# A change to a kernel

A Trainium2 kernel in raw Bass. Each change is traced through the code before it is run; then its result is given, and at the end why.

## The inputs

The reference program's inputs, by name, type and shape:

~~~text
x: float32 [3125, 256]
src: int32 [53125]
dst: int32 [53125]
L0_gnn_W1: float32 [256, 256]
L0_gnn_b1: float32 [256]
L0_gnn_W2: float32 [256, 256]
L0_gnn_b2: float32 [256]
L0_ffn_Wr: float32 [256, 8]
L0_ffn_br: float32 [8]
L0_ffn_ln_g: float32 [8, 256]
L0_ffn_ln_b: float32 [8, 256]
L0_ffn_W1: float32 [8, 256, 1024]
L0_ffn_b1: float32 [8, 1024]
L0_ffn_W2: float32 [8, 1024, 256]
L0_ffn_b2: float32 [8, 256]
L1_gnn_W: float32 [8, 256, 32]
L1_gnn_a: float32 [8, 160]
L1_ffn_gate_w: float32 [256, 16]
L1_ffn_gate_b: float32 [16]
L1_ffn_w1: float32 [16, 256, 512]
L1_ffn_b1: float32 [16, 512]
L1_ffn_w2: float32 [16, 512, 256]
L1_ffn_b2: float32 [16, 256]
L1_ffn_gamma: float32 [256]
L1_ffn_beta: float32 [256]
~~~

## The kernel

This version passes the check below. Parts that the changes do not touch are left out, as marked.

~~~python
import concourse.bass as bass
from concourse import mybir
from contextlib import ExitStack
F32 = mybir.dt.float32
BF16 = mybir.dt.bfloat16
FP16 = mybir.dt.float16
I32 = mybir.dt.int32
ALU = mybir.AluOpType
ACT = mybir.ActivationFunctionType
AX = mybir.AxisListType.X
P = 128
N, D, E = 3125, 256, 53125
KD = D // P
NT = -(-N // P)
TAIL = N - (NT - 1) * P
NR = NT * P
BINS = NT + 1
# ... lines 18 to 20 left out
SLOTS = 2 * HALF
# ... lines 22 to 24 left out
QP = -(-Q // 16) * 16
# ... lines 26 to 29 left out
HROW = D + HEADS
# ... lines 31 to 33 left out
DEPTH = 4
PIECE = 13
# ... lines 36 to 45 left out
class Names:
# ... lines 47 to 51 left out
    def __exit__(self, *error):
        if self.sems and error[0] is None:
# ... lines 54 to 65 left out
    def sem(self, name):
        self.sems.append(self.ctx.enter_context(self.nc.semaphore(f"{self.stage}_{name}")))
        return self.sems[-1]
# ... lines 69 to 75 left out
def tile_of(x, t):
    return x[:, bass.ds(t, 1), :].rearrange("p t d -> p (t d)")
# ... lines 78 to 81 left out
class Norm:
    GROUP = 5
    MINE = 3
    def __init__(self, m, tag):
        self.stats = m.sb(f"{tag}_stats", [P, NT, 6])
        self.mean = m.sb(f"{tag}_mean", [P, NT])
# ... lines 88 to 91 left out
        self.scale = m.sb(f"{tag}_scale", [P, NT])
# ... lines 93 to 95 left out
        self.scaled = m.sem(f"{tag}_scaled")
    def over_tiles(self, eng, first, last, step):
        with eng.Fori(0, NT // self.GROUP) as i:
            for j in range(first, last):
                op = step(self.GROUP * i + j)
        return op
    def count(self, nc, x, t):
        return nc.vector.bn_stats(self.stats[:, bass.ds(t, 1), :].rearrange("p t s -> p (t s)"), tile_of(x, t))
# ... lines 104 to 114 left out
    def scales(self, nc, ve):
        nc.vector.reciprocal(self.scale[:, :], self.root[:, :])
        ve.drain()
        nc.vector.scalar_tensor_tensor(self.shift[:, :], self.mean[:, :], -1.0, self.scale[:, :], ALU.mult, ALU.mult).then_inc(self.scaled, 1)
    def moments(self, nc, ve):
        self.variance(nc, ve)
        ve.wait_ge(self.rooted, 1)
        self.scales(nc, ve)
    def vector(self, nc, ve, x, z, done):
        self.over_tiles(ve, 0, self.GROUP, lambda t: self.count(nc, x, t))
        ve.drain()
        self.moments(nc, ve)
        self.over_tiles(ve, 0, self.MINE, lambda t: nc.vector.tensor_scalar(
            tile_of(z, t), tile_of(x, t), self.mean[:, bass.ds(t, 1)], self.scale[:, bass.ds(t, 1)], ALU.subtract, ALU.mult))
        ve.drain().then_inc(done, 1)
    def root_of_var(self, nc, act):
        act.wait_ge(self.var_ready, 1)
        nc.scalar.activation(self.root[:, :], self.var[:, :], ACT.Sqrt).then_inc(self.rooted, 1)
        act.wait_ge(self.scaled, 1)
        act.sem_inc(self.scaled, 1)
# ... lines 135 to 137 left out
    def scalar(self, nc, act, x, z, done):
        self.root_of_var(nc, act)
        self.over_tiles(act, self.MINE, self.GROUP, lambda t: self.write(nc, x, z, t))
        act.drain().then_inc(done, 1)
def constants(nc, c):
    with Names(nc, "const") as m:
        count = m.sb("count", [P, QP], I32)
# ... lines 145 to 147 left out
        with nc.Block() as block:
            @block.gpsimd
            def _(pool):
                nc.gpsimd.iota(count[:, :], pattern=[[1, QP]], base=0, channel_multiplier=0).then_inc(made, 1)
# ... lines 152 to 183 left out
def sort_edges(nc, c, e, o, a, x, w, low_d):
# ... lines 185 to 190 left out
    with Names(nc, "sort") as m:
        norm = Norm(m, "ln")
# ... lines 193 to 209 left out
        tiles = m.sb("tiles", [P, DEPTH, PIECE * BINS], FP16)
        high = m.sb("high", [P, DEPTH, BINS], FP16)
        rest = m.sb("rest", [P, DEPTH, PIECE * BINS], FP16)
# ... lines 213 to 236 left out
        filled, loaded, low_ready, low_out = m.sem("filled"), m.sem("loaded"), m.sem("low_ready"), m.sem("low_out")
# ... lines 238 to 245 left out
        squared, earlier_ready = m.sem("squared"), m.sem("earlier_ready")
        looked, picked = m.sem("looked"), m.sem("picked")
        end = m.sem("end")
        tick = m.sem("tick")
# ... lines 250 to 252 left out
        with nc.Block() as block:
            @block.sync
            def _(sp):
                sp.wait_ge(filled, 1)
                for rows_i, edges in ((src_rows, src), (dst_rows, dst)):
                    for g in range(3):
                        sp.dma_start(rows_i[:, g, :], edges[g * ROWG * P:(g + 1) * ROWG * P].rearrange("(c e) -> c e", e=P)).then_inc(loaded, 16)
                    sp.dma_start(rows_i[0:full // P, 3, :], edges[3 * ROWG * P:3 * ROWG * P + full // P * P].rearrange("(c e) -> c e", e=P)).then_inc(loaded, 16)
                    sp.dma_start(rows_i[full // P:full // P + 1, 3, 0:full % P], edges[E - full % P:E].rearrange("(c e) -> c e", c=1)).then_inc(loaded, 16)
# ... lines 262 to 286 left out
            def _(act):
                nc.scalar.activation(ident_h[:, :], c["ident"][:, :], ACT.Relu).then_inc(named, 1)
                act.wait_ge(cleared, 1)
                act.wait_ge(loaded, 160)
                load_nodes(act, x, a["x"], x_in)
                def make(n, s):
# ... lines 293 to 295 left out
                    nc.scalar.activation(tiles[:, s, :], in_tile[:, bass.ds(n * PIECE, PIECE), :].rearrange("p c t -> p (c t)"), ACT.Copy).then_inc(tiles_ready, 1)
# ... lines 297 to 304 left out
                    nc.scalar.activation(mine, mine, ACT.Relu, scale=-1.0, bias=c["ones"][:, 0:1]).then_inc(act_ready, 1)
                def keep(n, s):
                    act.wait_ge(counted, DEPTH + n + 1)
                    act.sem_inc(tick, 1)
                    nc.scalar.activation(local[:, bass.ds(n, 1), 1:, :].rearrange("p n c t -> p (n c t)"), ps[s][:, 0:PIECE * BINS], ACT.Copy).then_inc(kept, 1)
# ... lines 310 to 322 left out
                with act.Fori(0, NP // DEPTH) as i:
                    for s in range(DEPTH):
# ... lines 325 to 327 left out
                        nc.scalar.activation(tiles[:, s, :], in_tile[:, bass.ds(n * PIECE, PIECE), :].rearrange("p c t -> p (c t)"), ACT.Copy).then_inc(tiles_ready, 1)
                        for g, (lo, hi) in enumerate(GROUPS):
                            act.wait_ge(squared, NG * n + g + 1)
                            act.sem_inc(tick, 1)
                            nc.scalar.activation(earlier[:, s, lo * P:hi * P], sq[g][:, 0:(hi - lo) * P], ACT.Relu).then_inc(earlier_ready, 1)
                act.wait_ge(norm.var_ready, 1)
                nc.scalar.activation(norm.root[:, :], norm.var[:, :], ACT.Sqrt).then_inc(norm.rooted, 1)
            @block.tensor
            def _(pe):
# ... lines 337 to 357 left out
                def square(n, s):
                    pe.wait_ge(lane_ready, n + 1)
                    for g, (lo, hi) in enumerate(GROUPS):
# ... lines 361 to 367 left out
                        last.then_inc(squared, 1)
# ... lines 369 to 386 left out
                nc.tensor.matmul(ps_x[:, BINS:2 * BINS], c["before"][:, :], total[:, :], start=True, stop=True)
# ... lines 388 to 403 left out
            def _(ve):
# ... lines 405 to 408 left out
                nc.vector.tensor_scalar(later_h[:, :], c["before"][:, :], -1.0, None, ALU.add).then_inc(named, 1)
                ve.wait_ge(loaded, 160)
# ... lines 411 to 531 left out
                nc.vector.tensor_copy(e["tiles"][:, :], tile_i[:, 0:Q])
                ve.wait_ge(norm.rooted, 1)
# ... lines 534 to 546 left out
def place_edges(nc, c, e, o, w, x, y_d, slot_d):
    tile_f, dst_f, pos_q, pos_r, end_q, end_r = o["tile_f"], o["dst_f"], o["pos_q"], o["pos_r"], o["end_q"], o["end_r"]
    with Names(nc, "place") as m:
# ... lines 550 to 567 left out
        z_ready, turn_done, turn_kept, product, used, bias_ready, stored = (
            m.sem(n) for n in ("z_ready", "turn_done", "turn_kept", "product", "used", "bias_ready", "stored"))
        slots_ready, slots_turned, rows_kept, rows_out, end, tick = (
            m.sem(n) for n in ("slots_ready", "slots_turned", "rows_kept", "rows_out", "end", "tick"))
        groups = [(g, min(P, QP - g * P)) for g in range(-(-QP // P))]
        with nc.Block() as block:
            @block.sync
            def _(sp):
                with sp.Fori(0, NT) as t:
                    sp.wait_ge(used, t + 1)
                    sp.dma_start(y_d[bass.ds(t * P, P), :], tile_of(y, t)).then_inc(stored, 16)
# ... lines 579 to 581 left out
                sp.wait_ge(rows_out, 16 * len(groups))
                sp.wait_ge(stored, 16 * NT)
# ... lines 584 to 628 left out
            def _(act):
                def normalize(t, s):
                    nc.scalar.activation(z[:, s, :], tile_of(x, t), ACT.Identity,
                                         bias=w["ln"][:, 1, bass.ds(t, 1)], scale=w["ln"][:, 0, bass.ds(t, 1)]).then_inc(z_ready, 1)
                def keep(t, s):
                    act.wait_ge(turn_done, t + 1)
                    act.sem_inc(tick, 1)
                    nc.scalar.activation(turned[:, s, :], turn_ps[:, 0:D], ACT.Copy).then_inc(turn_kept, 1)
                def store(t, s):
                    act.wait_ge(product, t + 1)
                    act.sem_inc(tick, 1)
                    nc.scalar.activation(tile_of(x, t), out_ps[s][:, 0:D], ACT.Copy)
                    nc.scalar.activation(tile_of(y, t), out_ps[s][:, D:2 * D], ACT.Copy).then_inc(used, 1)
# ... lines 642 to 650 left out
                act.wait_ge(used, NT)
            @block.tensor
            def _(pe):
                def place(k, s):
# ... lines 655 to 657 left out
                def turn(t, s):
# ... lines 659 to 663 left out
                    last.then_inc(turn_done, 1)
                def project(t, s):
                    pe.wait_ge(turn_kept, t + 2)
                    pe.sem_inc(tick, 1)
                    nc.tensor.matmul(out_ps[s][:, 0:D], c["ident"][:, :], tile_of(x, t), start=True, stop=False)
# ... lines 669 to 683 left out
                with pe.Fori(0, NT // 2) as i:
                    for b in range(2):
                        t = 2 * i + b
                        for s in range(PLACES):
                            place(PLACES * t + s, s)
                            if s == 3:
                                turn(t, b)
                            if s == 9:
                                project(t, b)
                for t in range(NT // 2 * 2, EC // PLACES):
                    for s in range(PLACES):
                        place(PLACES * t + s, s)
                        if s == 3 and t < NT:
                            turn(t, 0)
                        if s == 9 and t < NT:
                            project(t, 0)
# ... lines 700 to 704 left out
                for g, n in groups:
                    last = nc.tensor.transpose(ps_x[0:n, g * P:(g + 1) * P], e["slot_src"][:, g * P:g * P + n], c["ident"][:, :])
                last.then_inc(slots_turned, 1)
class Project:
    def __init__(self, m, chunks, width, staged=None):
# ... lines 710 to 713 left out
        self.staged = m.sb("staged", [P, 2, chunks * P]) if staged is None else staged
        self.brought = m.sem("brought")
        self.turn_done, self.copied = m.sem("turn_done"), m.sem("copied")
        self.product, self.used = m.sem("product"), m.sem("used")
        self.tick = m.sem("project_tick")
    def over_tiles(self, eng, step, tiles=NT):
        with eng.Fori(0, tiles // 2) as i:
            for s in range(2):
                step(2 * i + s, s)
        for t in range(tiles // 2 * 2, tiles):
            step(t, t % 2)
    def tensor(self, nc, pe, ident, weight):
        pe.sem_inc(self.product, 2)
        pe.sem_inc(self.turn_done, 2)
        def turn(t, s):
            pe.wait_ge(self.brought, t + 1)
            pe.wait_ge(self.copied, t + 1)
            pe.sem_inc(self.tick, 1)
            for j in range(self.chunks):
                last = nc.tensor.transpose(self.turned_ps[s][:, j * P:(j + 1) * P], self.staged[:, s, j * P:(j + 1) * P], ident)
            last.then_inc(self.turn_done, 1)
        def multiply(t, s):
            pe.wait_ge(self.copied, 2 + t + 1)
            pe.wait_ge(self.used, t + 1)
            pe.sem_inc(self.tick, 1)
            for j in range(self.chunks):
                last = nc.tensor.matmul(self.out_ps[s][:, 0:self.width], self.turned[:, s, j * P:(j + 1) * P], weight(j),
                                        start=(j == 0), stop=(j == self.chunks - 1))
            last.then_inc(self.product, 1)
        def step(t, s):
            turn(t + 1, 1 - s)
            multiply(t, s)
# ... lines 746 to 772 stand in the diff
        bring(t, self.staged[:, s, 0:self.chunks * P]).then_inc(self.brought, 1)
    def pool(self, pool, bring):
        self.over_tiles(pool, lambda t, s: self.fetch(pool, bring, t, s))
    def vector(self, ve, bring, use):
        def fetch(t, s):
            self.fetch(ve, bring, t, s)
        ve.sem_inc(self.used, 2)
        def finish(t, s):
            ve.wait_ge(self.product, 2 + t + 1)
            ve.sem_inc(self.tick, 1)
            use(t, self.out_ps[s][:, 0:self.width]).then_inc(self.used, 1)
        def step(t, s):
            fetch(t + 2, s)
            finish(t, s)
        if bring is None:
            self.over_tiles(ve, finish)
            return
        for t in range(2):
            fetch(t, t)
        self.over_tiles(ve, step, NT - 2)
        for t in range(NT - 2, NT):
            finish(t, t % 2)
class Gather:
    def __init__(self, m, width, parts=(HALF,), rows=None):
        self.parts = parts
        self.rows = m.sb("rows", [P, SLOTS, width]) if rows is None else rows
# ... lines 799 to 803 left out
        self.tick = m.sem("gather_tick")
    def pool(self, nc, pool, e, table):
        turns = Q // SLOTS
        def bring(turn, b):
            nc.gpsimd.tensor_copy(self.index[:, b, :], e["slot_dst"][:, bass.ds(SLOTS * turn, SLOTS)]).then_inc(self.index_ready, 1)
        def gather(turn, b, last):
            starts = [h * HALF + sum(self.parts[:n]) for h in range(2) for n in range(len(self.parts))]
            for n, start in enumerate(starts):
                pool.wait_ge(self.freed, len(starts) * turn + n + 1)
                if n == 0:
                    pool.wait_ge(self.index_ready, turn + 1)
                pool.sem_inc(self.tick, 1)
                for s in range(start, start + self.parts[n % len(self.parts)]):
                    if s == SLOTS - 1 and not last:
                        bring(turn + 1, 1 - b)
                    pool.indirect_dma_start(out=self.rows[s] if isinstance(self.rows, list) else self.rows[:, s, :], out_offset=None, in_=table[:, :],
                                            in_offset=bass.IndirectOffsetOnAxis(ap=self.index[:, b, s:s + 1], axis=0)).then_inc(self.landed[s // 2], 16)
        bring(0, 0)
        with pool.Fori(0, turns // 2 - 1) as i:
            for b in range(2):
                gather(2 * i + b, b, False)
        for turn in range(turns - 2, turns):
            gather(turn, turn % 2, turn == turns - 1)
def tiles_of(nc, engine, e, part, count):
    return nc.values_load_multi_w_load_instructions(e["tiles"][0:1, bass.ds(part * count, count)], engines=[engine], min_val=0, max_val=NT - 1,
                                                    skip_runtime_bounds_check_because="tiles are held under NT when the table is made")[1]
def aggregate(nc, c, e, table, acc, bring, lent):
    banks = HALF // 2
    turns = Q // SLOTS
    with Names(nc, "sum0") as m:
# ... lines 834 to 837 left out
        apart, pick_ready, summed, added, tick = (m.sem(n) for n in ("apart", "pick_ready", "summed", "added", "tick"))
        with nc.Block() as block:
            @block.sync
            def _(sp):
                for n, part in enumerate(bring):
                    sp.wait_ge(summed, SLOTS * (n + 1))
                    part(sp)
# ... lines 845 to 848 left out
            def _(act):
                with act.Fori(0, turns) as i:
                    for h in range(2):
                        act.wait_ge(g.freed, 2 * i + h + 1)
                        act.sem_inc(tick, 1)
                        for s in range(HALF):
                            last = nc.scalar.activation(pick[h][:, s, :], c["count_f"][:, 0:P], ACT.Abs, scale=-1.0,
# ... lines 856 to 859 left out
                        nc.scalar.activation(pick[h], pick[h], ACT.Relu, scale=-1.0, bias=c["ones"][:, 0:1]).then_inc(pick_ready, 1)
# ... lines 861 to 897 left out
def aggregate_saved(nc, c, e, acc, odd, weight, saved_d):
# ... lines 899 to 902 left out
    with Names(nc, "sum1") as m:
        rows_in = m.sb("rows", [P, SLOTS, HROW])
        scaled = m.sb("scaled", [P, SLOTS, HROW])
# ... lines 906 to 908 left out
        apart, pick_ready, chosen, scaled_ready, summed, added, joined, weighed, tick = (
            m.sem(n) for n in ("apart", "pick_ready", "chosen", "scaled_ready", "summed", "added", "joined", "weighed", "tick"))
        count_ps = m.ps("count_ps")
        sums = (acc, odd)
        with nc.Block() as block:
# ... lines 914 to 927 left out
            def _(pool):
                def scale(i, p):
# ... lines 930 to 943 left out
            def _(act):
                def choose(i, f):
# ... lines 946 to 950 left out
                    nc.scalar.activation(scaled[:, f * FOUR:(f + 1) * FOUR, D:HROW],
                                         weight[:, bass.ds(n * FOUR * HEADS, FOUR * HEADS)].rearrange("p (s h) -> p s h", h=HEADS),
                                         ACT.Copy).then_inc(weighed, 1)
                    act.wait_ge(apart, n + 1)
                    act.sem_inc(tick, 1)
                    nc.scalar.activation(pick[:, f, 0:MINE, :], pick[:, f, 0:MINE, :], ACT.Relu, scale=-1.0, bias=c["ones"][:, 0:1]).then_inc(pick_ready, 1)
# ... lines 957 to 964 left out
            def _(pe):
                with pe.Fori(0, turns) as i:
                    for s in range(SLOTS):
                        f = s // FOUR
                        if s % FOUR == 0:
                            pe.wait_ge(pick_ready, 4 * i + f + 1)
                            pe.wait_ge(weighed, 4 * i + f + 1)
# ... lines 972 to 977 left out
                        nc.tensor.matmul(ps[s % banks][:, 0:HROW], pick[:, f, s % FOUR, :], scaled[:, s, :], start=True, stop=True).then_inc(summed, 1)
            @block.vector
            def _(ve):
# ... lines 981 to 1007 left out
                nc.vector.tensor_tensor(acc[:, :], acc[:, :], odd[:, :], ALU.add).then_inc(joined, 1)
                ve.wait_ge(joined, 1)
def route(nc, layer, c, e, a, x, acc, r, w, gate, gate_bias, z_d, again, bring):
# ... lines 1011 to 1014 left out
    with Names(nc, f"route{tag}") as m:
# ... lines 1016 to 1018 left out
        norm = Norm(m, "ln")
# ... lines 1020 to 1057 left out
        loaded, var_again, rooted_again, scales_ready = (m.sem(n) for n in ("loaded", "var_again", "rooted_again", "scales_ready"))
        turn_done, copied, product, weights_summed = (m.sem(n) for n in ("turn_done", "copied", "product", "weights_summed"))
# ... lines 1060 to 1064 left out
        groups = [slice(g, g + 5) for g in range(0, NT, 5)]
        spots = [(k, t) for k in range(TOP) for t in range(NT)]
        with nc.Block() as block:
            @block.sync
            def _(sp):
                sp.dma_start(gate_w[:, :, :], gate.rearrange("(k p) e -> p k e", p=P)).then_inc(loaded, 16)
                sp.dma_start(gate_b[:, :], gate_bias.partition_broadcast(P)).then_inc(loaded, 16)
# ... lines 1072 to 1074 left out
            def _(act):
                def keep(n):
                    act.wait_ge(table_ready, n + 1)
                    nc.scalar.dma_start(rows(z_d, groups[n].start, groups[n].stop), z[:, groups[n], :]).then_inc(kept, 16)
                nc.scalar.activation(again_root[:, 0:1], c["ones"][:, 0:1], ACT.Sqrt)
                for n, tiles in enumerate(PAIRED):
                    act.wait_ge(turn_done, n + 1)
                    if n >= 2:
                        act.wait_ge(product, n - 1)
                    nc.scalar.activation(turned[:, n % 2, 0:len(tiles) * D], turn_ps[n % 2][:, 0:len(tiles) * D], ACT.Copy).then_inc(copied, 1)
                    if n == ROOT_AFTER:
                        act.wait_ge(norm.var_ready, 1)
                        nc.scalar.activation(norm.root[:, :], norm.var[:, :], ACT.Sqrt).then_inc(norm.rooted, 1)
# ... lines 1088 to 1100 left out
                act.wait_ge(kept, 16 * len(groups))
                act.wait_ge(spots_known, 1)
                for k in range(TOP):
                    for n, tiles in enumerate(groups[:SHARE]):
# ... lines 1105 to 1108 left out
                        nc.scalar.activation(lane_hot[:, k, tiles, :], lane_hot[:, k, tiles, :], ACT.Relu, scale=-1.0, bias=c["ones"][:, 0:1]).then_inc(lanes_ready, 1)
            @block.tensor
            def _(pe):
                def turn(n):
# ... lines 1113 to 1116 left out
                    last.then_inc(turn_done, 1)
# ... lines 1118 to 1128 left out
                pe.wait_ge(loaded, 32)
# ... lines 1130 to 1142 left out
                for n, (k, t) in enumerate(spots):
# ... lines 1144 to 1146 left out
                    if t % 5 == 0:
                        if t // 5 < SHARE:
                            pe.wait_ge(lanes_ready, SHARE * k + t // 5 + 1)
                        else:
                            pe.wait_ge(lanes_behind, (len(groups) - SHARE) * k + t // 5 - SHARE + 1)
# ... lines 1152 to 1155 left out
            def _(ve):
# ... lines 1157 to 1174 left out
                ve.wait_ge(norm.rooted, 1)
                norm.scales(nc, ve)
                ve.drain()
                if again:
# ... lines 1179 to 1187 left out
                    nc.vector.tensor_tensor(z_shift[:, :], norm.shift[:, :], again_scale[:, :], ALU.mult).then_inc(scales_ready, 1)
# ... lines 1189 to 1223 left out
                nc.vector.tensor_tensor(first[:, :], best[:, 1, :], best[:, 0, :], ALU.subtract).then_inc(spread, 1)
# ... lines 1225 to 1265 left out
                ve.wait_ge(kept, 16 * len(groups))
# ... lines 1267 to 1312 left out
def experts(nc, layer, c, a, acc, r, w, z_d, ys_d):
    EX, NB, H, tag = layer["experts"], layer["blocks"], layer["hidden"], layer["name"]
    HC = H // P
    scaled = tag == "L0"
    func = ACT.Gelu if scaled else ACT.Relu
    w1_all, w2_sb, b1, b2 = w["first"], w["second"], a[f"{tag}_ffn_b1"], a[f"{tag}_ffn_b2"]
    with Names(nc, f"experts{tag}") as m:
# ... lines 1320 to 1338 left out
        turned, ready, hidden, acted, product, done, tick = (m.sem(n) for n in ("turned", "ready", "hidden", "acted", "product", "done", "tick"))
        loads = 16 * (1 + (2 if scaled else 0))
        with nc.Block() as block:
# ... lines 1342 to 1371 left out
            def _(pe):
                def turn(b, s, place, count):
                    pe.wait_ge(x_in[place], 16 * count)
# ... lines 1375 to 1403 left out
                def step(b, j, count):
                    turn(b + 1, (j + 1) % 2, (j + 1) % FEW, count)
                    hide(b, j % 2)
                    finish(b - 1, (j + 1) % 2)
# ... lines 1408 to 1437 left out
            def _(ve):
                def scale(b, s, lagging):
# ... lines 1440 to 1452 left out
                def shift(b, s, count):
                    ex = ve.value_load(r["owner"][0:1, bass.ds(b, 1)], min_val=0, max_val=EX - 1)
                    ve.wait_ge(product, 2 + b + 1)
                    if count is not None:
                        ve.wait_ge(y_out[s], 16 * count)
# ... lines 1458 to 1476 left out
def combine(nc, layer, r, ys_d, target, after):
    tag = layer["name"]
    with Names(nc, f"combine{tag}") as m:
        ys = m.sb("ys", [P, FEW, TOP, D])
        first, used, end, tick = m.sem("first"), m.sem("used"), m.sem("end"), m.sem("tick")
        landed = [m.sem(f"landed{s}") for s in range(FEW)]
        extra = after(m) if after else None
        with nc.Block() as block:
            @block.sync
            def _(sp):
                if extra:
                    extra.load(sp)
                def fetch(t, s, n):
                    sp.wait_ge(used, t + 1)
# ... lines 1491 to 1496 left out
                if extra:
                    extra.store(sp)
            @block.vector
            def _(ve):
                ve.sem_inc(used, FEW)
# ... lines 1502 to 1506 left out
                def some(t, places, n, turn):
                    tiles = [(t + j, s) for j, s in enumerate(places)]
# ... lines 1509 to 1512 left out
                    for mine, s in tiles:
                        ve.wait_ge(first, mine + 1)
                        ve.sem_inc(tick, 1)
                        add(1, mine, s, n, used)
                    if extra:
                        for mine, s in tiles:
                            ve.wait_ge(used, FEW + mine + 1)
# ... lines 1520 to 1529 left out
            if extra:
                extra.rest(block)
class Finish:
    GROUP = 5
    def __init__(self, nc, m, a, x, z, z_d, out):
        self.nc, self.a, self.x, self.z, self.z_d, self.out = nc, a, x, z, z_d, out
        self.affine = m.sb("affine", [P, 2, D])
        self.norm = Norm(m, "ln")
        self.affine_in, self.started = m.sem("affine_in"), m.sem("started")
        self.loaded, self.normed, self.total, self.stored = m.sem("loaded"), m.sem("normed"), m.sem("total"), m.sem("stored")
        self.groups = [slice(g, g + self.GROUP) for g in range(0, NT, self.GROUP)]
    def before(self, ve):
# ... lines 1542 to 1544 left out
        ve.wait_ge(self.loaded, 16)
        ve.sem_inc(self.started, 1)
    def each(self, t):
        self.norm.count(self.nc, self.z, t)
    def vector(self, ve):
        nc, x, z = self.nc, self.x, self.z
        self.norm.moments(nc, ve)
        for n, tiles in enumerate(self.groups):
            ve.wait_ge(self.normed, n + 1)
            nc.vector.tensor_tensor(z[:, tiles, :], z[:, tiles, :], self.affine[:, 0, :].unsqueeze(1).to_broadcast([P, self.GROUP, D]), ALU.mult)
            ve.drain()
            nc.vector.tensor_tensor(x[:, tiles, :], x[:, tiles, :], z[:, tiles, :], ALU.add).then_inc(self.total, 1)
    def rest(self, block):
        nc, z = self.nc, self.z
        @block.scalar
        def _(act):
            self.norm.root_of_var(nc, act)
            for tiles in self.groups:
                for t in range(tiles.start, tiles.stop):
                    last = self.norm.write(nc, z, z, t)
                last.then_inc(self.normed, 1)
    def load(self, sp):
        for j, name in enumerate(("L1_ffn_gamma", "L1_ffn_beta")):
            sp.dma_start(self.affine[:, j, :], self.a[name].partition_broadcast(P)).then_inc(self.affine_in, 16)
        sp.dma_start(self.z[:, :, :], rows(self.z_d, 0, NT)).then_inc(self.loaded, 16)
    def store(self, sp):
        for n, tiles in enumerate(self.groups):
            sp.wait_ge(self.total, n + 1)
            full = min(tiles.stop, NT - 1)
            sp.dma_start(rows(self.out, tiles.start, full), self.x[:, tiles.start:full, :]).then_inc(self.stored, 16)
        sp.dma_start(self.out[(NT - 1) * P:N, :], self.x[0:TAIL, NT - 1, :]).then_inc(self.stored, 16)
        sp.wait_ge(self.stored, 16 * (len(self.groups) + 1))
def heads(nc, c, a, x, acc, split, h_d, coef):
# ... lines 1578 to 1584 stand in the diff
        att = m.sb("att", [P, HEADS, 5, HD])
        ends = m.sb("ends", [P, 3, D])
        line = m.sb("line", [1, 2, KD, HEADS, HPART])
        row = m.sb("row", [P, NT, WIDTH])
        rest = m.sb("rest", [P, 2, G, D])
        work = m.sb("work", [P, 2, G, D])
        square = m.sb("square", [P, NT, HEADS])
        term = m.sb("term", [P, 3, NT, HEADS])
# ... lines 1593 to 1602 stand in the diff
            @block.sync
            def _(sp):
                sp.dma_start(w[:, :, 0:D], a["L1_gnn_W"].rearrange("(k p) o -> p k o", p=P)).then_inc(loaded, 16)
                sp.dma_start(att[:, :, :, :].rearrange("p h f d -> p (h f d)"), a["L1_gnn_a"].rearrange("h f -> (h f)").partition_broadcast(P)).then_inc(loaded, 16)
                for n, tiles in enumerate(groups):
                    sp.wait_ge(row_ready, n + 1)
                    sp.dma_start(rows(h_d, tiles.start, tiles.stop), row[:, tiles, 0:HROW]).then_inc(stored, 16)
# ... lines 1610 to 1628 stand in the diff
                flat = line[:, :, :, :, :].rearrange("p j f h d -> p (j f h d)")
                for j in range(2 * KD):
                    last = nc.tensor.transpose(coef_ps[:, j:j + 1], flat[:, j * P:(j + 1) * P], c["ident"][0:1, 0:1])
                last.then_inc(turned, 1)
                pe.wait_ge(w_ready, 1)
# ... lines 1634 to 1640 stand in the diff
                nc.vector.tensor_scalar(by_head(ends[:, 2, :]), att[:, :, 4, :], 0.5, None, ALU.mult)
                for j, scale in enumerate((1.0, -0.5)):
                    for f in range(KD):
                        last = nc.vector.tensor_scalar(line[:, j, f, :, :], att[0:1, :, 3 + j, f:HD:KD], scale, None, ALU.mult)
                last.then_inc(line_ready, 1)
                ve.drain()
                for j in range(2):
                    nc.vector.tensor_tensor(scaled[:, j, :, :], w[:, :, 0:D], ends[:, j, :].unsqueeze(1).to_broadcast([P, KD, D]), ALU.mult)
                ve.drain()
                for j in range(2):
                    last = nc.vector.tensor_reduce(w[:, :, D + j * HEADS:D + (j + 1) * HEADS], scaled[:, j, :, :].rearrange("p k (h d) -> p k h d", d=HD), AX, ALU.add)
                last.then_inc(w_ready, 1)
# ... lines 1653 to 1684 stand in the diff
                    nc.vector.tensor_copy(split[:, :, part, D:HROW], term[:, part, :, :])
                    ve.drain()
# ... lines 1687 to 1692 stand in the diff
    PARTS = 3
    WP = PARTS * HEADS
    with Names(nc, "scores") as m:
        g = Gather(m, HROW, parts=(EARLY, HALF - EARLY))
        lanes = m.sb("lanes", [P, 2, HALF * P], FP16)
        minus = m.sb("minus", [P, 2, HALF * P], BF16)
        node = m.sb("node", [P, PAIRS, 2, PARTS, HROW], BF16)
        size = m.sb("size", [P, HP, 2, KD, P])
        joint = m.sb("joint", [P, HP, 2, P])
        ends = m.sb("ends", [P, 2, HALF, HEADS])
        total = m.sb("total", [P, HALF, HEADS])
        centre = m.sb("centre", [P, 1])
        W = QP * HEADS
        NB = W // 512
        IN = 512 // P
        diff_ps = [m.ps(f"diff_ps{s}") for s in range(HP)]
        sum_ps = [m.ps(f"sum_ps{s}") for s in range(2)]
        lanes_in = [m.sem(f"lanes_in{s}") for s in range(2)]
        saved = [[m.sem(f"saved{s}{part}") for part in range(2)] for s in range(2)]
        minus_ready, staged, diffed, absed, sized, joined, reduced, kept, tick = (
            m.sem(n) for n in ("minus_ready", "staged", "diffed", "absed", "sized", "joined", "reduced", "kept", "tick"))
# ... lines 1714 to 1720 left out
        def chunk(row, f):
            return row[:, f:D:KD]
        with nc.Block() as block:
            @block.sync
            def _(sp):
                def spread(half, f):
                    sp.dma_start(lanes[:, f, :], slot_d[bass.ds(half * HALF, HALF), :].rearrange("c e -> (c e)").partition_broadcast(P)).then_inc(lanes_in[f], 16)
# ... lines 1728 to 1750 left out
            def _(pe):
                def differ(i, p):
# ... lines 1753 to 1755 left out
                    pe.wait_ge(staged, PAIRS * i + p + 1)
                    pe.wait_ge(joined, PAIRS * i + p + 1)
                    pe.sem_inc(tick, 1)
                    for j in range(2):
                        s = 2 * p + j
                        for f in range(KD):
                            out = diff_ps[p % HP][:, (KD * j + f) * P:(KD * j + f + 1) * P]
                            nc.tensor.matmul(out, chunk(g.rows[:, s, :], f), c["ident"][:, :], start=True, stop=False, is_transpose=True)
                            for part in range(PARTS):
                                last = nc.tensor.matmul(out, chunk(node[:, p, j, part, :], f), minus[:, s // HALF, s % HALF * P:(s % HALF + 1) * P],
                                                        start=False, stop=(part == PARTS - 1))
                    last.then_inc(diffed, 1)
                def reduce(i, p):
# ... lines 1769 to 1772 left out
                    for j in range(2):
                        s, half = 2 * p + j, p // HP
                        out = sum_ps[half][:, s % HALF * WP:(s % HALF + 1) * WP]
# ... lines 1776 to 1799 left out
            def _(act):
                act.wait_ge(centred, 1)
                for n in range(NB):
                    if n >= HP:
                        act.wait_ge(nodes_turned, n - HP + 1)
                    nc.scalar.activation(by_block(n).rearrange("p (b h g) -> p b h g", h=HEADS, g=GROUPS),
                                         nodes[:, n * IN:(n + 1) * IN, :].unsqueeze(2).to_broadcast([P, IN, HEADS, GROUPS]), ACT.Copy).then_inc(spread_out, 1)
# ... lines 1807 to 1812 left out
                def release(i, f, part):
                    first, last = (0, EARLY) if part == 0 else (EARLY, HALF)
                    act.wait_ge(kept, 2 * i + f + 1)
                    act.wait_ge(saved[f][part], 16 * (last - first) // 2 * (i + 1))
                    act.sem_inc(tick, 1)
                    nc.scalar.activation(ends[:, f, first:last, :], g.rows[:, f * HALF + first:f * HALF + last, D:HROW], ACT.Copy).then_inc(g.freed, 1)
# ... lines 1819 to 1840 left out
            def _(ve):
                def keep(half, f):
                    ve.wait_ge(reduced, PAIRS + half * HP + HP)
                    nc.vector.tensor_reduce(total[:, :, :], sum_ps[f][:, 0:HALF * WP].rearrange("p (s k h) -> p s h k", h=HEADS, k=PARTS), AX, ALU.add)
                    ve.drain()
                    ve.wait_ge(g.freed, 4 + 2 * half + 2)
# ... lines 1847 to 1853 left out
                def stage(i, p, tiles):
# ... lines 1855 to 1858 left out
                    last.then_inc(staged, 1)
# ... lines 1860 to 1867 left out
                def half(i, f, first=False, last=False):
# ... lines 1869 to 1907 left out
def edge_softmax(nc, c, e, score, weight, sums, node_t, change):
# ... lines 1909 to 1911 left out
    with Names(nc, "softmax") as m:
# ... lines 1913 to 1936 left out
        with nc.Block() as whole_block:
# ... lines 1938 to 1961 left out
            def _(act):
                for part in sums:
                    nc.scalar.activation(part[:, :], c["ones"][:, 0:1].to_broadcast([P, NT * HROW]), ACT.Copy, scale=0.0).then_inc(cleared, 1)
# ... lines 1965 to 1970 left out
            def _(ve):
# ... lines 1972 to 2011 left out
                def bound(n):
                    ve.wait_ge(returned, n + 1)
                    mine = rows[:, n * IN:(n + 1) * IN, :]
                    nc.vector.tensor_tensor(mine, mine, ps[n][:, :].rearrange("p (b r) -> p b r", b=IN), ALU.subtract).then_inc(bounded, 1)
# ... lines 2016 to 2022 left out
def weights_of(layer, a, w):
    EX, H, tag = layer["experts"], layer["hidden"], layer["name"]
    low = f"{tag}_ffn_W" if tag == "L0" else f"{tag}_ffn_w"
    def part(ex):
# ... lines 2027 to 2033 left out
def feed_forward(nc, layer, c, e, a, x, acc, dram, out, ahead=None):
# ... lines 2035 to 2056 left out
def build(nc, a, out):
    with Names.whole, Names(nc, "all") as keep:
# ... lines 2059 to 2078 left out
        with Names(nc, "sums0") as m:
            acc = m.sb("acc", [P, NT * D])
            feed_forward(nc, LAYERS[0], c, e, a, x, acc, dram, out,
                         lambda bring, lent: aggregate(nc, c, e, y_d, acc, bring, lent))
        with Names(nc, "sums1") as s:
            acc = s.sb("acc", [P, NT * HROW])
            with Names(nc, "gnn1") as m:
# ... lines 2086 to 2090 left out
                with Names(nc, "gnn1a") as k:
                    split = k.sb("split", [P, NT, 3, HROW], BF16)
# ... lines 2093 to 2121 left out
~~~

## The check

Each version is built for the chip and then run in the instruction-level simulator with its race detector on. The run must end, and the outputs must be finite and agree with the reference within bounds. A version can fail by a data race, a semaphore race, a deadlock, NaN or inf, wrong values, a read of memory that it has not written, or a refusal by the build. The simulator fills memory that was never written with NaN and refuses most reads of bytes that still belong to an earlier tile. The race detector takes semaphore waits and drains, with what follows from them, as order. Queue order serves between TensorE's matmuls and transposes, except in the row-tile case below; on another engine it does not order a compute instruction's write after an earlier compute instruction's read, whatever the distance. It also counts as data races, when nothing orders them, two engines on one PSUM bank and 32-partition quadrant, reads included; two matmuls from different row tiles of one tiling mode into one bank and quadrant; and two Pool instructions in which different Q7 cores both read or both write the same 16 partitions, the cores being counted from each operand's start partition. A wait on an engine's compute instruction covers its earlier compute instructions. Most reads of SBUF or PSUM bytes last written under another tensor's name are refused, padding included.

## Change 1, to the kernel above

~~~diff
--- before.py
+++ after.py
@@ -746,27 +746,17 @@
         turn(0, 0)
         self.over_tiles(pe, step, NT - 1)
         multiply(NT - 1, (NT - 1) % 2)
-    def scalar(self, nc, act, keep=None):
+    def scalar_steps(self, nc, act, keep):
         act.sem_inc(self.copied, 2)
+        act.sem_inc(self.used, 2)
         def copy(t, s):
             act.wait_ge(self.turn_done, 2 + t + 1)
             act.wait_ge(self.product, t + 1)
-            act.sem_inc(self.tick, 1)
             nc.scalar.activation(self.turned[:, s, :], self.turned_ps[s][:, 0:self.chunks * P], ACT.Copy).then_inc(self.copied, 1)
         def store(t, s):
             act.wait_ge(self.product, 2 + t + 1)
-            act.sem_inc(self.tick, 1)
             nc.scalar.activation(keep(t), self.out_ps[s][:, 0:self.width], ACT.Copy).then_inc(self.used, 1)
-        if keep is None:
-            self.over_tiles(act, copy)
-            return
-        act.sem_inc(self.used, 2)
-        def step(t, s):
-            copy(t + 1, 1 - s)
-            store(t, s)
-        copy(0, 0)
-        self.over_tiles(act, step, NT - 1)
-        store(NT - 1, (NT - 1) % 2)
+        return copy, store
     def fetch(self, eng, bring, t, s):
         eng.wait_ge(self.turn_done, t + 1)
         eng.sem_inc(self.tick, 1)
@@ -1578,7 +1568,6 @@
     G = 5
     WIDTH = HROW + HEADS
     with Names(nc, "heads") as m:
-        z = acc[:, 0:NT * D].rearrange("p (t d) -> p t d", d=D)
         norm = Norm(m, "ln")
         w = m.sb("w", [P, KD, WIDTH])
         scaled = m.sb("scaled", [P, 2, KD, D])
@@ -1593,10 +1582,9 @@
         coef_ps = m.ps("coef_ps")
         project = Project(m, KD, WIDTH)
         line_ready, turned = m.sem("line_ready"), m.sem("turned")
-        loaded, normed, tick, w_ready, rounded, left, row_ready, stored = (
-            m.sem(n) for n in ("loaded", "normed", "tick", "w_ready", "rounded", "left", "row_ready", "stored"))
+        loaded, tick, w_ready, rounded, left, squared, weighed, row_ready, stored = (
+            m.sem(n) for n in ("loaded", "tick", "w_ready", "rounded", "left", "squared", "weighed", "row_ready", "stored"))
         groups = [slice(g, g + G) for g in range(0, NT, G)]
-        ALONE = 3
         def by_head(ap):
             return ap.rearrange("p (h d) -> p h d", d=HD)
         with nc.Block() as block:
@@ -1610,19 +1598,36 @@
                 sp.wait_ge(stored, 16 * len(groups))
             @block.gpsimd
             def _(pool):
-                pool.wait_ge(normed, 2)
+                pool.wait_ge(norm.scaled, 1)
                 pool.sem_inc(tick, 1)
-                project.pool(pool, lambda t, place: nc.gpsimd.tensor_copy(place, tile_of(z, t)))
+                project.pool(pool, lambda t, place: nc.gpsimd.tensor_scalar(place, tile_of(x, t), norm.mean[:, bass.ds(t, 1)], norm.scale[:, bass.ds(t, 1)],
+                                                                            ALU.subtract, ALU.mult))
             @block.scalar
             def _(act):
-                norm.scalar(nc, act, x, z, normed)
-                project.scalar(nc, act, lambda t: tile_of(row, t))
-                for n, tiles in enumerate(groups[ALONE:]):
-                    act.wait_ge(project.used, 2 + tiles.stop)
-                    nc.scalar.activation(split[:, tiles, 0, 0:D], row[:, tiles, 0:D], ACT.Copy).then_inc(rounded, 1)
-                    for part in range(2):
-                        act.wait_ge(left, 2 * n + part + 1)
-                        nc.scalar.activation(split[:, tiles, 1 + part, 0:D], rest[:, part, :, :], ACT.Copy).then_inc(rounded, 1)
+                norm.root_of_var(nc, act)
+                def square_of(n):
+                    act.wait_ge(weighed, n + 1)
+                    nc.scalar.activation(work[:, 0, :, :], row[:, groups[n], 0:D], ACT.Square).then_inc(squared, 1)
+                def round_off(n, part):
+                    act.wait_ge(left, 2 * n + part)
+                    nc.scalar.activation(split[:, groups[n], part, 0:D], rest[:, part - 1, :, :], ACT.Copy).then_inc(rounded, 1)
+                copy, store = project.scalar_steps(nc, act, lambda t: tile_of(row, t))
+                act.sem_inc(weighed, 1)
+                copy(0, 0)
+                for t in range(NT):
+                    if t + 1 < NT:
+                        copy(t + 1, (t + 1) % 2)
+                    store(t, t % 2)
+                    n, k = t // G - 1, t % G
+                    if n >= 0 and k == 0:
+                        square_of(n)
+                    if n >= 0 and k == 2:
+                        round_off(n, 1)
+                    if n >= 0 and k == 4:
+                        round_off(n, 2)
+                square_of(len(groups) - 1)
+                for part in (1, 2):
+                    round_off(len(groups) - 1, part)
             @block.tensor
             def _(pe):
                 pe.wait_ge(line_ready, 1)
@@ -1634,7 +1639,9 @@
                 project.tensor(nc, pe, c["ident"][:, :], lambda j: w[:, j, :])
             @block.vector
             def _(ve):
-                norm.vector(nc, ve, x, z, normed)
+                norm.over_tiles(ve, 0, norm.GROUP, lambda t: norm.count(nc, x, t))
+                ve.drain()
+                norm.moments(nc, ve)
                 ve.wait_ge(loaded, 32)
                 nc.vector.tensor_tensor(by_head(ends[:, 0, :]), att[:, :, 1, :], att[:, :, 2, :], ALU.add)
                 nc.vector.tensor_tensor(by_head(ends[:, 1, :]), att[:, :, 0, :], att[:, :, 2, :], ALU.subtract)
@@ -1653,32 +1660,21 @@
                 ve.wait_ge(turned, 1)
                 nc.vector.tensor_copy(coef[:, :, :].rearrange("p j f -> p (j f)"), coef_ps[:, 0:2 * KD])
                 half = ends[:, 2, :].unsqueeze(1).to_broadcast([P, G, D])
-                def rounded_part(n, tiles, part):
-                    if n >= ALONE:
-                        ve.wait_ge(rounded, 3 * (n - ALONE) + part + 1)
-                        return
-                    source = row[:, tiles, 0:D] if part == 0 else rest[:, part - 1, :, :]
-                    nc.vector.tensor_copy(split[:, tiles, part, 0:D], source)
-                    ve.drain()
                 for n, tiles in enumerate(groups):
                     mine = row[:, tiles, 0:D]
                     ve.wait_ge(project.used, 2 + tiles.stop)
-                    nc.vector.tensor_tensor(work[:, 0, :, :], mine, half, ALU.mult)
-                    rounded_part(n, tiles, 0)
-                    op = nc.vector.tensor_tensor(rest[:, 0, :, :], mine, split[:, tiles, 0, 0:D], ALU.subtract)
-                    if n >= ALONE:
-                        op.then_inc(left, 1)
+                    nc.vector.tensor_copy(split[:, tiles, 0, 0:D], mine)
                     ve.drain()
-                    nc.vector.tensor_tensor(work[:, 1, :, :], work[:, 0, :, :], mine, ALU.mult)
-                    rounded_part(n, tiles, 1)
-                    op = nc.vector.tensor_tensor(rest[:, 1, :, :], rest[:, 0, :, :], split[:, tiles, 1, 0:D], ALU.subtract)
-                    if n >= ALONE:
-                        op.then_inc(left, 1)
-                    ve.drain()
+                    if n >= 1:
+                        ve.wait_ge(rounded, 2 * n - 1)
+                    nc.vector.tensor_tensor(rest[:, 0, :, :], mine, split[:, tiles, 0, 0:D], ALU.subtract).then_inc(left, 1)
+                    ve.wait_ge(squared, n + 1)
+                    nc.vector.tensor_tensor(work[:, 1, :, :], work[:, 0, :, :], half, ALU.mult).then_inc(weighed, 1)
+                    ve.wait_ge(rounded, 2 * n + 1)
+                    nc.vector.tensor_tensor(rest[:, 1, :, :], rest[:, 0, :, :], split[:, tiles, 1, 0:D], ALU.subtract).then_inc(left, 1)
                     nc.vector.tensor_reduce(square[:, tiles, :], work[:, 1, :, :].rearrange("p t (h d) -> p t h d", d=HD), AX, ALU.add)
                     ve.drain()
                     nc.vector.tensor_tensor(row[:, tiles, D:HROW], row[:, tiles, D:HROW], square[:, tiles, :], ALU.add).then_inc(row_ready, 1)
-                    rounded_part(n, tiles, 2)
                 nc.vector.scalar_tensor_tensor(term[:, 0, :, :], row[:, :, HROW:WIDTH], -1.0, square[:, :, :], ALU.mult, ALU.subtract)
                 ve.drain()
                 for part in range(3):
@@ -1687,6 +1683,7 @@
                     if part < 2:
                         nc.vector.tensor_tensor(term[:, part + 1, :, :], term[:, part, :, :], split[:, :, part, D:HROW], ALU.subtract)
                         ve.drain()
+                ve.wait_ge(rounded, 2 * len(groups))
 def scores(nc, c, e, split, h_d, saved_d, slot_d, coef, score, node_t, change):
     turns = Q // SLOTS
     HP = HALF // 2
~~~

### Trace

**Step 1. The diff in order.**
- `Project.scalar` becomes `scalar_steps`: it does the increments `copied` +2 and `used` +2, drops both `tick` increments, and returns `copy` and `store`.
- `heads` drops the `z` view of `acc`.
- Semaphores: `normed` goes, and so does the constant `ALONE`; `squared` and `weighed` arrive.
- Pool: waits on `norm.scaled` and normalizes x into `staged` with `tensor_scalar`.
- Act: `root_of_var`, then 25 unrolled tiles with `square_of` and `round_off` mixed in. It touches `turned`, `row`, `work[0]`, `split` parts 1 and 2, and `rest`.
- Vector: statistics and moments only, then a new group loop over `split` part 0, `rest`, `work[1]` and `square`.
- Vector end: a wait for `rounded` at `2 * len(groups)`.

**Step 2. Sizes.** N=3125 gives NT=25, G=5, five groups, D=256, KD=2. `scalar_steps` allocates nothing and no buffer grows. Two semaphores replace one.

**Step 3. Does Pool read finished moments?** `scales` runs the reciprocal, `ve.drain()`, then the shift with `.then_inc(self.scaled, 1)`. The wait covers Vector's earlier instructions, so mean and scale are complete. Act adds a second increment only after `act.wait_ge(self.scaled, 1)`, so the first increment is always Vector's, and `wait_ge(norm.scaled, 1)` can be met in one way only. The arithmetic, subtract mean then multiply by scale, is what the removed Vector write used.

**Step 4. Is the Pool operation legal?** x, mean, scale and `staged` are all in SBUF, and nothing is in PSUM. Both pointer scalars come from `m.sb` calls of the same form, with one dtype. Each operand starts at partition 0 and the operation is elementwise, so a Q7 core stays on its own 16 partitions. The Trainium skill on GPSIMD describes that core mapping but does not list `tensor_scalar` on that engine, so a small doubt stays.

**Step 5. Staging slots.** `fetch(t)` waits for `turn_done >= t+1`. PE adds 2 first, so t=0 and 1 pass; t=2 needs 3, which is turn(0) finished; t=24 needs 25, turn(22). Slot reuse is ordered. `acc` is no longer written here, and the printed `heads` no longer reads it.

**Step 6. Act against PE.** copy(t) needs `turn_done >= t+3`, meaning turn(t), and `product >= t+1`, meaning multiply(t-2), which frees `turned[s]`. multiply(t) needs `copied >= t+3` and `used >= t+1`, meaning store(t-2). At t=24 no further copy is issued; 25 copies and 25 stores leave both semaphores at 27. The removed `tick` increments were never waited on, and the loop is now unrolled; `route` has the same two-waits-then-activation form.

**Step 7. `weighed`.** Act adds 1 before its first wait. Vector's first increment needs `squared >= 1`, which needs square_of(0), behind Act's own increment. square_of(n) needs n+1, which is 1 plus n Vector increments. Only one history meets each wait.

**Step 8. First group by hand.** Act passes store(4), then copy(6), store(5), square_of(0) at t=5. Vector has `used >= 7`, writes split part 0, drains, writes rest[0] and makes `left` 1. It waits for `squared >= 1`, writes work[1], and makes `weighed` 2. At t=7 round_off(0,1) needs `left >= 1` and makes `rounded` 1. Vector then writes rest[1] and `left` is 2. At t=9 round_off(0,2) needs 2. Nothing circular.

**Step 9. Middle and last groups.** For n=2, Vector needs `rounded >= 3`, round_off(1,1), before rewriting rest[0]; then `rounded >= 5`, which covers round_off(1,2)=4, before rewriting rest[1]. At t=24, round_off(3,2) needs `left >= 8`. Then square_of(4) needs `weighed >= 5`, group 3's product. The last two roundings need 9 and 10. Vector ends on 10, equal to `2 * len(groups)`.

**Step 10. Writes after earlier reads.** work[0] is rewritten by Act after `weighed` from the Vector product. Vector rewrites work[1] and rest[0] after the previous group's drain before the row addition. split part 1 is read by Vector only after `rounded >= 2n+1`. No same-engine write follows an unordered read.

**Step 11. Is square_of ordered after the stores that fill `row`?** The old path had `act.wait_ge(project.used, 2 + tiles.stop)`; the new one does not. At t=5, store(5)'s wait on product 8 implies only `used >= 6`, so stores through 3. Store(4) is not covered by a wait, but copy(6) and store(5) stand between. At the end store(24) is followed by round_off(3,2) and then square_of(4). Neither `left >= 8` nor `weighed >= 5` implies `used >= 27`. This is a read after a write on one engine, one activation apart at the closest.

**Step 12. A second place of that form.** Vector writes work[1], then rest[1], then `tensor_reduce` reads work[1]; the drain formerly there is gone. `rounded >= 2n+1` depends on `left` from rest[0], issued before work[1], so it covers nothing here. Again exactly one instruction lies between. Adjacent pairs keep drains: split part 0 to rest[0], and `square` to the row addition.

**Step 13. What do these distances mean?** The Trainium skill on VectorE says a same-engine read directly after its write can be stale, and that a semaphore, a drain-like ordering or one intervening DVE operation removes it; for ScalarE it reports the stale read only for adjacent instructions and gives no measured distance cure. The check states that distance never helps a write after a read, and says nothing as strict of a read after a write. Both exposed pairs have a full 1280-element operation between (for store(4), two 256-wide-or-larger ones). That supports acceptance without proving it.

**Step 14. Values.** row² times `half` replaces row times `half` times row. The three split parts are still row, first remainder, second remainder. `Square` is an ordinary activation.

**Step 15. Weighing.** Counts, slot reuse and liveness close. Callers of `Project.scalar` in omitted lines cannot be seen. The riskiest new access is square_of(4) reading tile 24 after store(24), separated by round_off(3,2) alone, with the work[1] reduction beside it. If the detector wants a wait for every read after a write, it is a data race. The intervening operations make a pass somewhat likelier.

Verdict before the run: it passes the check (chance of passing: 60 in 100).

### Result

The version failed with a data race.

~~~text
RaceCondition: Single-core race (core 0)
READ(heads_row) without proper synchronization with prior op WRITE(heads_row) which is Activation instruction #1455, but this READ is only synchronized with Activation instructions through #1454.
Prior Instruction I-6975 : ACT Activation wait:S[heads_product]>=7 out=[dt.float32@heads_row_set+1088:[[6800, 128], [1, 272]]] in=[dt.float32@heads_out_ps0_set:[[512, 128], [1, 272]], 0, 1, 0] func=ActivationFunctionType.Copy  update:S[heads_used]++1
Current Instruction I-6982 : ACT Activation wait:S[heads_weighed]>=1 out=[dt.float32@heads_work_set:[[2560, 128], [1, 1280]]] in=[dt.float32@heads_row_set:[[6800, 128], [272, 5], [1, 256]], 0, 1, 0] func=ActivationFunctionType.Square  update:S[heads_squared]++1
~~~

## Trying a fix

Step 11 found it: I-6975 waits for `heads_product` at 7, so it is store(4), writing `heads_row` at 1088. I-6982 is square_of(0), waiting only for `heads_weighed` at 1. It needs the `project.used` wait. Step 12's `work[1]` reduction has the same slip and needs its drain.

~~~diff
--- before.py
+++ after.py
@@ -1607,4 +1607,5 @@
                 norm.root_of_var(nc, act)
                 def square_of(n):
+                    act.wait_ge(project.used, 2 + groups[n].stop)
                     act.wait_ge(weighed, n + 1)
                     nc.scalar.activation(work[:, 0, :, :], row[:, groups[n], 0:D], ACT.Square).then_inc(squared, 1)
@@ -1673,4 +1674,5 @@
                     ve.wait_ge(rounded, 2 * n + 1)
                     nc.vector.tensor_tensor(rest[:, 1, :, :], rest[:, 0, :, :], split[:, tiles, 1, 0:D], ALU.subtract).then_inc(left, 1)
+                    ve.drain()
                     nc.vector.tensor_reduce(square[:, tiles, :], work[:, 1, :, :].rearrange("p t (h d) -> p t h d", d=HD), AX, ALU.add)
                     ve.drain()
~~~

The wait asks for 7, 12, 17, 22 and 27, which covers the five stores of each group. Those stores are already issued, so no cycle arises. A later store's increment follows the counted ones, and Vector already waits on the same counts. The drain completes the `work[1]` write and changes no count. What remains is a fault the first one hid, such as Pool's `tensor_scalar` or a caller in the left-out lines. Chance of passing: 86 in 100.

The patched version passed the check.

The pass confirms that the two added orders together satisfy the check; the patched version was not run on a chip. The `used` wait cures the reported fault. The `ve.drain()` was not tested alone, so its need is not proven. It also makes the reduction wait for the `rest[1]` write, which it does not read; directly after the `work[1]` write it would avoid that. Otherwise the change stays whole.

## Why change 1 failed

The deciding rule is the check's, and the message confirms it: on Activation, waits and drains, with what follows from them, order a read after a write, and issue order does not. Before the change, `act.wait_ge(project.used, 2 + tiles.stop)` stood ahead of Act's read of `row`.

Chip harm is unclear: the Trainium skill on VectorE gives stale reads between adjacent instructions, ScalarE included, but here two activations intervene.

The trace in hindsight. Step 11 found the exact pair and derived the coverage rightly: `used >= 6`, "so stores through 3". Step 13 then let it go: "Both exposed pairs have a full 1280-element operation between", though it granted for `store(4)` two operations "256-wide-or-larger". It carried a chip measurement, one intervening VectorE operation, over to ScalarE and to the race detector. The check accepts waits and drains and grants queue order to TensorE alone; its extra sentence on writes after reads does not free reads after writes.

Step 12's derivation is sound too. `rounded >= 2n+1` reaches back only to the `rest[0]` write, so the reduction's read of `work[1]` likely would be reported as well; no run showed it. On a chip, the measured VectorE case suggests that the intervening `rest[1]` operation would hide it.

Step 15 named square_of(4) after store(24) as the riskiest access, but the detector stopped at the first group. The counts in steps 5 to 9 hold, and with the added orders the patched version passed.

To carry over. When a consumer moves onto the engine that produces its data and its completion wait is dropped, trace the remaining waits to the last producing instruction; on ScalarE or VectorE, intervening instructions do not satisfy this race detector.
